# A change to a kernel

A Trainium2 kernel in raw Bass. Each change is traced through the code before it is run; then its result is given, and at the end why.

## The inputs

From the reference program:

~~~python
kernel_name = 'mk_conv_seq_d1_conv_nchw256_22ac59'
~~~

The reference program's inputs, by name, type and shape:

~~~text
x: float32 [8, 256, 56, 56]
L0_conv_xq_w: float32 [512, 128]
L0_conv_xq_b: float32 [512]
L0_conv_xk_w: float32 [512, 128]
L0_conv_xk_b: float32 [512]
L0_conv_xv_w: float32 [512, 128]
L0_conv_xv_b: float32 [512]
L0_conv_xp_w: float32 [128, 512]
L0_conv_xp_b: float32 [128]
L0_conv_rel_x: float32 [4, 3136]
L0_conv_yq_w: float32 [512, 128]
L0_conv_yq_b: float32 [512]
L0_conv_yk_w: float32 [512, 128]
L0_conv_yk_b: float32 [512]
L0_conv_yv_w: float32 [512, 128]
L0_conv_yv_b: float32 [512]
L0_conv_yp_w: float32 [128, 512]
L0_conv_yp_b: float32 [128]
L0_conv_rel_y: float32 [4, 3136]
L0_conv_cp_w: float32 [256, 256]
L0_conv_cp_b: float32 [256]
L0_conv_m1_w: float32 [512, 256]
L0_conv_m1_b: float32 [512]
L0_conv_m2_w: float32 [256, 512]
L0_conv_m2_b: float32 [256]
L0_conv_ls1: float32 [256, 1, 1]
L0_conv_ls2: float32 [256, 1, 1]
~~~

## The kernel

This version passes the check below. Parts that the changes do not touch are left out, as marked.

~~~python
from contextlib import ExitStack
import concourse.bass as bass
from concourse import mybir
F32 = mybir.dt.float32
F32R = mybir.dt.float32r
ALU = mybir.AluOpType
ACT = mybir.ActivationFunctionType
AX_X = mybir.AxisListType.X
P = 128
B, DIM, L = 8, 256, 56
HW = L * L
NH = 4
HALF = DIM // 2
HD = DIM // 2
SCALE = float(HD) ** -0.5
T = DIM // P
FT = 2 * DIM // P
SEQ = 4
ROWS = 2 * SEQ
BLK = ROWS * L
IMG = L // ROWS
BLOCKS = B * IMG
PHASES = BLOCKS
STEPS = 2 * PHASES
LQ = L // NH
PAIR = 2 * ROWS
PW = PAIR * LQ
PAD = 64
QR = PAD + L
QW = 2 * SEQ * L
LAG = 5
NCOL = 30
C_QB, C_VB, C_PB, C_CPB, C_M1B, C_M2B, C_LS1, C_LS2 = 0, 8, 16, 18, 20, 24, 26, 28
def attended(q):
    if q < 3:
        return 1, q
    if q > 53 or q % 2:
        return 0, (q - 3) // 2 if q <= 53 else q - 28
    return 1, q // 2 + 1
def axial_block_kernel(nc, xseq, xtok, xtail, wq, wk, wv, wpT, cpT, m1T, m2T, columns, ls_rows, rel_tiled, out):
    ctx = ExitStack()
    with ctx:
        def sb(name, shape, dt=F32):
            return ctx.enter_context(nc.sbuf_tensor(name, shape, dt))
        def bank(name):
            return ctx.enter_context(nc.psum_tensor(name, [P, 512], F32))
        def sem(name):
            return ctx.enter_context(nc.semaphore(name))
# ... lines 49 to 69 left out
        xt = sb("xt", [P, 2, SEQ, P])
        xt_hi = sb("xt_hi", [P, 2, SEQ, P], F32R)
        xt_lo = sb("xt_lo", [P, 2, SEQ, P], F32R)
        u = sb("u", [P, ROWS, NH, L])
        score = sb("score", [QR, 2, QW])
# ... lines 75 to 78 left out
        prob = sb("prob", [QR, 16, PAD])
        pt_hi = sb("pt_hi", [P, 2, 2, NH * L], F32R)
        pt_lo = sb("pt_lo", [P, 2, 2, NH * L], F32R)
        z_parts = sb("z_parts", [P, 2, 4, NH, 4, SEQ, LQ], F32R)
        z_hi, z_lo = z_parts[:, 0], z_parts[:, 1]
# ... lines 84 to 99 left out
        ps_s = ctx.enter_context(nc.psum_tensor("ps_s", [P, 2, 512], F32))
# ... lines 101 to 122 left out
        ohi_prep = sem("ohi_prep")
        olo_prep = sem("olo_prep")
        obias_done = sem("obias_done")
        obias_prep = sem("obias_prep")
# ... lines 127 to 152 left out
        pthi_made = sem("pthi_made")
        ptlo_made = sem("ptlo_made")
        z_done = sem("z_done")
        z0_out = sem("z0_out")
        z1_out = sem("z1_out")
        z0_lo_made = sem("z0_lo_made")
        z1_lo_made = sem("z1_lo_made")
        o_done = sem("o_done")
        o_half_out = sem("o_half_out")
# ... lines 162 to 185 left out
        nethi_late, netlo_late = (w[:, :, :, :].rearrange("p a b c -> p (a b c)")[:, 0:T * BLK]
                                  .rearrange("p (t n) -> p t n", t=T) for w in (xt_hi, xt_lo))
        x_tails = [x_tail, xs, xt[:, :, :, :].rearrange("p a b c -> p (a b c)")[:, 0:T * BLK]
                   .rearrange("p (t n) -> p t n", t=T)]
        AX_LATE = 0
        FIRST = PHASES - LAG - 1
        def tail_arrived(eng, c):
            if isinstance(c, int) and c > FIRST:
                turn, k = divmod(c - FIRST, 3)
                eng.wait_ge((tail_in, late_in, last_in)[k], 16 * (turn + (FIRST + 1 if k == 0 else 1)))
                return x_tails[k]
            eng.wait_ge(tail_in, 16 * c + 16)
            return x_tail
        def projected(c):
            if isinstance(c, int) and c > FIRST:
                return 8 * (PHASES - 2 + (c - FIRST) // 2) + 4
            return 8 * (c + LAG) + 4
        def known(v, least=1):
            return not isinstance(v, int) or v >= least
        def weighed(part, buf, k, sq):
            if buf == 0:
                return part[:, :, :, k].rearrange("p h m (s a) i -> p s h m (a i)", a=2)[:, sq]
            return part[:, k].rearrange("p m h (s a) i -> p s h m (a i)", a=2)[:, sq]
        def probs_of(ps):
            return ps[:, 0:QW].rearrange("p (n i m) -> p n m i", n=8, m=NH)
        def parity(part, h):
            return part[:, :, :, :].rearrange("p k a (g h c) -> p (k a g) h c", g=2, h=2)[:, :, h].rearrange(
                "p n (m i) -> p n m i", m=NH)
        def weighed_ps(kk, sq):
            return ps_z[2 * kk + sq][:, 0:2 * NH * L].rearrange("p (h m n) -> p h m n", h=NH, m=NH)
        def head(part, buf, h, m):
            if buf == 0:
                return part[:, h, m].rearrange("p c s i -> p c (s i)")
            return part[:, :, m, h].rearrange("p c s i -> p c (s i)")
        def head_parts(buf, h, m):
            if buf == 0:
                return z_parts[:, :, h, m].rearrange("p k c s i -> p k c (s i)")
            return z_parts[:, :, :, m, h].rearrange("p k c s i -> p k c (s i)")
        def y_rows(img, col, n):
            v = ay[:, :].rearrange("p (a h w) -> p a w h", a=2, h=L)
            return v[:, bass.ds(img, 1), bass.ds(col, n), :].rearrange("p a w h -> p (a w) h")
# ... lines 227 to 229 left out
            def load_weights(b, ws, sem_in):
                for w in ws:
                    src = (wq, wk, wv, wpT)[w]
                    sp.dma_start(stage[b][:, w], src[b].rearrange("(h d) c -> d h c", d=P)).then_inc(sem_in, 16)
            def load_rel(b):
                for h in range(NH):
                    w = 2 * L - 1
                    src = rel_tiled[b, h, L - 1:L - 1 + L * (w - 1)].rearrange("(i j) -> i j", j=w - 1)[:, 0:L]
                    at = PAD * (h % 2)
                    sp.dma_start(rel[at:at + L, b, h // 2, :], src).then_inc(rel_in[b], 16)
            def load_columns(hs, br, blk):
                src = xseq[br, bass.ds(blk, 1)].rearrange("b p n -> p (b n)")
                sp.dma_start(xs[:, hs, :], src).then_inc(xs_in[hs], 16)
            def load_rows(hs, br, blk):
                for sq in range(2):
                    src = xtok[br, bass.ds(blk, 1), sq].rearrange("b j n -> j (b n)")
                    dst = xt[PAD * sq:PAD * sq + L, hs].rearrange("p a c -> p (a c)")
                    sp.dma_start(dst, src).then_inc(xt_in[hs], 16)
            def load_tail(c, dst=x_tail, sem_in=tail_in):
                src = xtail[bass.ds(c, 1)].rearrange("b p n -> p (b n)")
                sp.dma_start(dst[:, :, :].rearrange("p t n -> p (t n)"), src).then_inc(sem_in, 16)
            def store(c, buf):
                for t in range(T):
                    sp.wait_ge(out_made, 2 * c + 3 + t)
                    dst = out[bass.ds(c, 1), :, t * BLK:(t + 1) * BLK].rearrange("b p n -> p (b n)")
                    sp.dma_start(dst, buf[:, t, :]).then_inc(stored[t], 16)
# ... lines 256 to 274 left out
            def rows(q, hs, br, blk):
                sp.wait_ge(xthi_made, 2 * q + hs + 1)
                sp.wait_ge(xtlo_made, 2 * q + hs + 1)
                load_rows(hs, br, blk)
            def columns_of(s, hs, br, blk):
                sp.wait_ge(xlo_made, s + 1)
                sp.wait_ge(s_done, s + 1)
                load_columns(hs, br, blk)
# ... lines 283 to 320 left out
        def _(pe):
# ... lines 322 to 326 left out
            def three(ps, w_hi, w_lo, a_hi, a_lo, first, last):
                mm(ps, w_lo, a_hi, start=first, stop=False)
                mm(ps, w_hi, a_lo, start=False, stop=False)
                return mm(ps, w_hi, a_hi, start=False, stop=last)
            def query_weights(n, b, bank):
                pe.wait_ge(vectors_in, 16)
                pe.wait_ge(qk_in[b], 32)
                for h in range(NH):
                    last = mm(bank[:, h * P:(h + 1) * P], st_q[b][:, h], st_k[b][:, h], start=True, stop=True)
                last.then_inc(u_prep, 1)
                for h in range(NH):
                    at = b * NH + h
                    last = mm(ps_mlp[1][:, at:at + 1], st_k[b][:, h], cols[:, C_QB + at:C_QB + at + 1],
                              start=True, stop=True)
                last.then_inc(u_prep, 1)
            def output_weight(b, h, bank):
                pe.wait_ge(vp_in[b], 32)
                mm(bank[:, :], st_v[b][:, h], st_p[b].rearrange("p m o -> p (m o)"),
                   start=True, stop=True).then_inc(o_prep, 1)
            def output_bias(b, bank):
                for m in range(NH):
                    last = mm(bank[:, 0:NH], st_p[b][:, m], cols[:, C_VB + b * NH:C_VB + (b + 1) * NH],
                              start=(m == 0), stop=(m == NH - 1))
                last.then_inc(obias_done, 1)
            def first_query(hs, br, h):
                pe.wait_ge(xhi_made[hs], 1)
                pe.wait_ge(xlo_made, hs + 1)
                three(ps_first[hs][h][:, 0:BLK], u_hi[:, br, h], u_lo[:, br, h], x_hi[:, hs, :], x_lo[:, hs, :],
                      True, True).then_inc(u_done, 1)
            def second_branch(q, hs):
                b = 1 - BR0
                if q == 0 and hs == 0:
                    pe.wait_ge(olo_prep, NH)
                    pe.wait_ge(obias_prep, 1)
                    query_weights(1, b, ps_mlp[0])
                if q in (1, 2):
                    n = 2 * (q - 1) + hs
                    if n < 2:
                        pe.wait_ge(ulo_prep, 2 * T)
                    else:
                        pe.wait_ge(olo_prep, NH + n - 1)
                    output_weight(b, n, ps_mlp[n % 2])
                    if n == NH - 1:
                        pe.wait_ge(olo_prep, 2 * NH - 1)
                        output_bias(b, ps_mlp[0])
            def scores(s, hs):
                pe.wait_ge(u_out, 4 * s + 4)
                for kk in range(2):
                    for pair in range(2):
                        for hp in range(2):
                            for sq in range(2):
                                n = 4 * kk + 2 * sq + pair
                                at = ((kk * 2 + pair) * 2 + sq) * L
                                for h in range(2):
                                    last = mm(ps_s[PAD * h:PAD * h + L, hp, at:at + L], u[:, n, 2 * hp + h, :],
                                              xs[:, hs, n * L:(n + 1) * L], start=True, stop=True)
                last.then_inc(s_done, 1)
            def probs_t(s):
                pe.wait_ge(prob_made, s + 1)
                if known(s):
                    pe.wait_ge(z0_out, 2 * s)
                    pe.wait_ge(z1_out, 2 * s)
                    pe.wait_ge(z0_lo_made, 2 * s)
                    pe.wait_ge(z1_lo_made, 2 * s)
                pe.sem_inc(turned, 1)
                last = [None, None]
                for n in range(8):
                    first = 8 * (n % 2) + 2 * (n // 2)
                    for h in range(2):
                        rows = slice(PAD * h, PAD * h + L)
                        last[h] = nc.tensor.transpose(ps_pt[h][:, n * L:(n + 1) * L],
                                                      prob[rows, first:first + 2, :].rearrange("p s j -> p (s j)"),
                                                      ident[rows, rows])
                for h in range(2):
                    last[h].then_inc(pt_done, 1)
            def weigh(s, hs):
                pe.wait_ge(xthi_made, s + 1)
                pe.wait_ge(xtlo_made, s + 1)
                pe.wait_ge(pthi_made, 2 * s + 2)
                pe.wait_ge(ptlo_made, 2 * s + 2)
                for kk in (1, 0):
                    if kk == 0 and known(s):
                        pe.wait_ge(o_out, 4 * s)
                    for pair in range(2):
                        for n, (x_part, p_part) in enumerate(((xt_lo, pt_hi), (xt_hi, pt_lo), (xt_hi, pt_hi))):
                            for sq in range(2):
                                at = slice(PAD * sq, PAD * sq + L)
                                to = ps_z[2 * kk + sq][:, 0:2 * NH * L].rearrange("p (n a i) -> p n a i", a=2, i=LQ)
                                last = mm(to[:, :, pair, :], x_part[at, hs, 2 * kk + pair, :],
                                          p_part[at, kk, pair, :].rearrange("p (n i) -> p n i", i=LQ),
                                          start=(n == 0), stop=(n == 2))
                    last.then_inc(z_done, 1)
            def query(q, hs, br, h):
                s = 2 * q + hs
                pe.wait_ge(xhi_made[hs], q + 1)
                pe.wait_ge(xlo_made, s + 1)
                if known(s):
                    if h < 2:
                        pe.wait_ge(added, s)
                    else:
                        pe.wait_ge(u_out, 4 * s + h - 1)
                elif h >= 2:
                    pe.wait_ge(u_out, h - 1)
                three(ps_un[h % 2][:, 0:BLK], u_hi[:, br, h], u_lo[:, br, h], x_hi[:, hs, :], x_lo[:, hs, :],
                      True, True).then_inc(u_done, 1)
            def project(s, hs, br, h, buf):
                pe.wait_ge(z0_out, 2 * s + 2)
                pe.wait_ge(z1_out, 2 * s + 2)
                pe.wait_ge(z0_lo_made, 2 * s + 2)
                pe.wait_ge(z1_lo_made, 2 * s + 2)
                both = ps_o[h % 2][:, 0:2 * PW].rearrange("p (k c n) -> p k c n", k=2, c=4)
                for m in range(NH):
                    mm(both, o_hi[:, br, h, m], head_parts(buf, h, m), start=(m == 0), stop=False)
                for m in range(NH):
                    last = mm(both[:, 0], o_lo[:, br, h, m], head(z_hi, buf, h, m), start=False, stop=(m == NH - 1))
                last.then_inc(o_done, 1)
            def compress_part(ps, t, i, hi, lo):
                return three(ps[:, 0:BLK], cp_hi[:, i, t * P:(t + 1) * P], cp_lo[:, i, t * P:(t + 1) * P],
                             hi[:, i, :], lo[:, i, :], i == 0, i == T - 1)
            def compress(c):
                for t in range(T):
                    pe.wait_ge(out_made, 2 * c + 1 + t)
                for t in range(T):
                    for i in range(T):
                        if t == 0:
                            pe.wait_ge(cpinhi_made, 2 * c + 3 + i)
                            pe.wait_ge((cpinlo_x_made, cpinlo_y_made)[i], c + 1)
                        last = compress_part(ps_mlp[t], t, i, mo[:, 0:2], mo[:, 2:4])
                    last.then_inc(cp_done, 1)
            def expand_tile(c, ps, t, hi, lo):
                for i in range(T):
                    if t == 0:
                        pe.wait_ge(nethi_made, 2 * c + 1 + i)
                        pe.wait_ge(netlo_made, 2 * c + 1 + i)
                    last = three(ps[:, 0:BLK], m1_hi[:, i, t * P:(t + 1) * P], m1_lo[:, i, t * P:(t + 1) * P],
                                 hi[:, i, :], lo[:, i, :], i == 0, i == T - 1)
                last.then_inc(m1_done, 1)
            def expand(c, tiles):
                for t in tiles:
                    if t >= 2:
                        pe.wait_ge(hid_made, 4 * c + t - 1)
                    else:
                        pe.wait_ge(net_made, 2 * c + 1 + t)
                    expand_tile(c, ps_mlp[t % 2], t, mo[:, 0:2], mo[:, 2:4])
            def contract_tile(c, ps, t, late=False):
                for i in range(FT):
                    if late and t == 0:
                        pe.wait_ge(late_hi_made, 4 * (c - FIRST) + i + 1)
                        if i == 2:
                            pe.wait_ge(late_lo2_made, c - FIRST + 1)
                        else:
                            pe.wait_ge(late_lo_made, 3 * (c - FIRST) + min(i, 2) + 1)
                    if not late and t == 0:
                        pe.wait_ge(hidhi_made, 3 * c + 3 + max(i, 1))
                        if i < 2:
                            pe.wait_ge(hidlo_a_made, c + 2)
                        else:
                            pe.wait_ge(hidlo_b_made, 2 * c + 1 + i)
                    last = three(ps[:, 0:BLK], m2_hi[:, i, t * P:(t + 1) * P], m2_lo[:, i, t * P:(t + 1) * P],
                                 hid_hi[:, i, :], hid_lo[:, i, :], i == 0, i == FT - 1)
                last.then_inc(m2_done, 1)
            def contract(c, t):
                pe.wait_ge(hid_made, 4 * c + 3 + t)
                contract_tile(c, ps_mlp[t], t)
            def phase(q, cur, prev, later, c=None, buf=0):
                s = 2 * q
                scores(s + 1, 1)
# ... lines 494 to 527 left out
                if isinstance(q, int) and q in (0, 3):
                    pe.wait_ge(olo_prep, NH if q == 0 else 2 * NH)
                project(s, 1, cur[0], 0, buf)
                if c is not None and not (isinstance(c, int) and c == FIRST):
                    compress(c)
                project(s, 1, cur[0], 1, buf)
                if later is not None:
                    probs_t(s + 1)
                if isinstance(c, int) and c == FIRST:
                    late_compress(c)
            def late_compress(c):
                if c > FIRST:
                    pe.wait_ge(net_made, 2 * c)
                else:
                    pe.wait_ge(z0_out, 2 * STEPS)
                    pe.wait_ge(z1_out, 2 * STEPS)
                    pe.wait_ge(z0_lo_made, 2 * STEPS)
                    pe.wait_ge(z1_lo_made, 2 * STEPS)
                for i in range(T):
                    pe.wait_ge(cpinhi_made, 2 * c + 3 + i)
# ... lines 548 to 564 left out
            for h in range(NH):
                first_query(1, br0, h)
            pe.wait_ge(olo_prep, 1)
            output_bias(br0, ps_mlp[0])
            for h in range(2, NH):
# ... lines 570 to 593 left out
            for c in range(FIRST, BLOCKS):
                for t in range(FT):
                    if c > FIRST:
                        pe.wait_ge(hid_made, 4 * c - 3 + t)
                    elif t < 2:
                        pe.wait_ge(out_made, 2 * c + 1 + t)
                    expand_tile(c, ps_hid[t], t, nethi_late, netlo_late)
# ... lines 601 to 606 left out
        @block.scalar
        def _(act):
            act.dma_start(cols[:, :], columns).then_inc(vectors_in, 16)
            act.sem_inc(cpinhi_made, 2)
            act.sem_inc(o_half_out, 4)
            act.sem_inc(o_out, 4)
            def query_weights_out(n, b, bank):
                act.wait_ge(u_prep, 2 * n + 1)
                nc.scalar.activation(u_hi[:, b].rearrange("p h c -> p (h c)"), bank[:, :], ACT.Copy,
                                     scale=SCALE).then_inc(uhi_prep, 1)
            def output_weight_out(n, b, h, bank):
                act.wait_ge(o_prep, n + 1)
                nc.scalar.activation(o_hi[:, b, h].rearrange("p m o -> p (m o)"), bank[:, :],
                                     ACT.Copy).then_inc(ohi_prep, 1)
            def second_branch(q, hs):
                if q == 0 and hs == 0:
                    query_weights_out(1, 1 - BR0, ps_mlp[0])
                if q in (1, 2):
                    n = 2 * (q - 1) + hs
                    output_weight_out(NH + n, 1 - BR0, n, ps_mlp[n % 2])
            def query_out(s, h, br, bank=None):
                act.wait_ge(u_done, 4 * s + h + 1)
                if known(s):
                    act.wait_ge(s_done, s)
                bank = ps_un[h % 2] if bank is None else bank
                nc.scalar.activation(u[:, :, h, :], bank[:, 0:BLK].rearrange("p (s i) -> p s i", i=L),
                                     ACT.Identity, bias=u_bias[:, br, h:h + 1]).then_inc(u_out, 1)
            def columns_hi(q, hs):
                act.wait_ge(xs_in[hs], 16 * q + 16)
                act.wait_ge(u_done, 8 * q + 4 * hs - 4)
                nc.scalar.activation(x_hi[:, hs, :], xs[:, hs, :], ACT.Copy).then_inc(xhi_made[hs], 1)
            def rows_hi(q, hs):
                act.wait_ge(xt_in[hs], 32 * q + 32)
                if known(q):
                    act.wait_ge(z_done, 4 * q + 2 * hs - 2)
                nc.scalar.activation(xt_hi[:, hs].rearrange("p a c -> p (a c)"),
                                     xt[:, hs].rearrange("p a c -> p (a c)"), ACT.Copy).then_inc(xthi_made, 1)
            def exps(s):
                act.wait_ge(shifted, s + 1)
                if known(s):
                    act.wait_ge(prob_made, s)
                nc.scalar.activation(expd[:, :, :].rearrange("p h n -> p (h n)"),
                                     score[:, :, :].rearrange("p h n -> p (h n)"), ACT.Exp).then_inc(exped, 1)
            def probs_hi(s):
                for h in range(2):
                    act.wait_ge(pt_done, 2 * s + h + 1)
                    if known(s):
                        act.wait_ge(z_done, 2 * s)
                    nc.scalar.activation(parity(pt_hi, h), probs_of(ps_pt[h]), ACT.Copy).then_inc(pthi_made, 1)
            def z_out(s, hs, buf):
                for n, kk in enumerate((1, 0)):
                    act.wait_ge(z_done, 2 * s + n + 1)
                    if known(s):
                        act.wait_ge(o_done, 2 * s)
                    for sq, made in ((0, z0_out), (1, z1_out)):
                        nc.scalar.activation(weighed(z_hi, buf, 2 * hs + kk, sq), weighed_ps(kk, sq),
                                             ACT.Copy).then_inc(made, 1)
            def project_out(s, k, br, pair):
                act.wait_ge(o_done, 2 * s + k % 2 + 1)
                if br == 0:
                    if isinstance(pair, int) and pair == BLOCKS // 2 - 1:
                        act.wait_ge(cpin_y_made, 14 + IMG * (B - 1))
                        dst = ay[:, AX_LATE:AX_LATE + 2 * BLK]
                    else:
                        if known(pair, 2):
                            act.wait_ge(cpin_x_made, 2 * pair - 2)
                        dst = ax[:, bass.ds(pair % 2 * 2 * BLK, 2 * BLK)]
                    dst = dst.rearrange("p (s n i) -> p n s i", n=NH, i=LQ)[:, k]
                for e in range(2):
                    src = ps_o[k % 2][:, e * PW // 2:(e + 1) * PW // 2].rearrange("p (s i) -> p s i", i=LQ)
                    if br == 0:
                        to = dst[:, e * ROWS:(e + 1) * ROWS, :]
                    else:
                        blk = 2 * pair + e
                        if known(blk // IMG, 2):
                            act.wait_ge(cpin_y_made, IMG * (blk // IMG) + 7)
                        to = y_rows(blk // IMG % 2, blk % IMG * ROWS, ROWS)
                        to = to.rearrange("p s (n i) -> p n s i", n=NH)[:, k]
                    nc.scalar.activation(to, src, ACT.Identity, bias=o_bias[:, br, k:k + 1]).then_inc(o_half_out, 1)
            def split_cpin(c, t, src, dst):
                act.wait_ge((cpin_x_made, cpin_y_made)[t], (0, 14)[t] + c + 1)
                if dst is mo:
                    act.wait_ge(m1_done, 4 * c + 4)
                else:
                    act.wait_ge(u_done, 4 * STEPS)
                    act.wait_ge(cp_done, 2 * c + 2)
                nc.scalar.activation(dst[:, t, :], src[:, t, :], ACT.Copy).then_inc(cpinhi_made, 1)
            def hidden(c, t, ps):
                if t == 0 and isinstance(c, int) and c > FIRST:
                    act.wait_ge(late_hi_made, 4 * (c - FIRST))
                    act.wait_ge(late_lo_made, 3 * (c - FIRST))
                    act.wait_ge(late_lo2_made, c - FIRST)
                elif t == 0:
                    act.wait_ge(hidhi_made, 3 * c + 3)
                    act.wait_ge(hidlo_a_made, c + 1)
                    act.wait_ge(hidlo_b_made, 2 * c + 2)
                act.wait_ge(m1_done, 4 * c + t + 5)
                nc.scalar.activation(hid[:, t, :], ps[:, 0:BLK], ACT.Gelu,
                                     bias=cols[:, C_M1B + t:C_M1B + t + 1]).then_inc(hid_made, 1)
            def phase(q, cur, prev, later, after, c=None, buf=0):
                s = 2 * q
                z_out(s, 0, buf)
                if later is not None:
                    query_out(s + 2, 0, later[0])
                    query_out(s + 2, 1, later[0])
                exps(s + 1)
                if c is not None and known(c):
                    nc.scalar.activation(warm[:, :], cols[:, 0:1], ACT.Gelu)
                    hidden(c - 1, 0, ps_mlp[0])
                if later is not None:
                    query_out(s + 2, 2, later[0])
                if c is not None and known(c):
                    hidden(c - 1, 1, ps_mlp[1])
                if later is not None:
                    query_out(s + 2, 3, later[0])
                if isinstance(q, int) and q < 3:
                    second_branch(q, 0)
                if prev is not None:
                    project_out(s, 2, *prev)
                    project_out(s, 3, *prev)
                if c is not None and known(c):
                    hidden(c - 1, 2, ps_mlp[0])
                probs_hi(s + 1)
                if c is not None and known(c):
                    hidden(c - 1, 3, ps_mlp[1])
                    nc.scalar.activation(warm[:, :], cols[:, 0:1], ACT.Exp)
                s = 2 * q + 1
                z_out(s, 1, buf)
                if later is not None:
                    query_out(s + 2, 0, later[0])
                    query_out(s + 2, 1, later[0])
                if c is not None:
                    dsts = (cpin_late, cphi_late) if isinstance(c, int) and c == FIRST else (hid, mo)
                    split_cpin(c, 0, *dsts)
                    split_cpin(c, 1, *dsts)
                if later is not None:
                    exps(s + 1)
                    query_out(s + 2, 2, later[0])
                    query_out(s + 2, 3, later[0])
                    if isinstance(q, int) and q < 3:
                        second_branch(q, 1)
                    rows_hi(q + 1, 0)
                    if after:
                        columns_hi(q + 2, 0)
                    rows_hi(q + 1, 1)
                project_out(s, 0, *cur)
                if later is not None:
                    probs_hi(s + 1)
                project_out(s, 1, *cur)
            br0 = attended(0)[0]
            query_weights_out(0, br0, ps_z[0])
            act.wait_ge(ulo_prep, 2)
            for h in range(NH):
                query_out(0, h, br0, ps_first[0][h])
            rows_hi(0, 0)
            rows_hi(0, 1)
            for h in range(2):
                output_weight_out(h, br0, h, ps_ow[h])
            query_out(1, 0, br0, ps_first[1][0])
            exps(0)
            for h in range(1, NH):
                query_out(1, h, br0, ps_first[1][h])
            for h in range(2, NH):
                output_weight_out(h, br0, h, ps_ow[h])
            probs_hi(0)
            columns_hi(1, 0)
            act.wait_ge(obias_prep, 1)
            for q in range(7):
                if q == 2:
                    act.wait_ge(ulo_prep, 2 * T)
                if q == 3:
                    act.wait_ge(obias_prep, T)
                    act.wait_ge(mlp_lo_prep, 3)
                phase(q, attended(q), attended(q - 1) if q else None, attended(q + 1), True,
                      q - LAG if q >= LAG else None, q % 2)
            with act.Fori(0, 23) as i:
                phase(2 * i + 7, (0, i + 2), (1, i + 4), (1, i + 5), True, 2 * i + 2, 1)
                phase(2 * i + 8, (1, i + 5), (0, i + 2), (0, i + 3), True, 2 * i + 3, 0)
            for q in range(53, PHASES):
                phase(q, attended(q), attended(q - 1), attended(q + 1) if q + 1 < PHASES else None, q + 2 < PHASES,
                      q - LAG, q % 2)
            for k in (2, 3):
                project_out(STEPS, k, *attended(PHASES - 1))
            nc.scalar.activation(warm[:, :], cols[:, 0:1], ACT.Gelu)
            for c in range(FIRST, BLOCKS):
                if c + 1 < BLOCKS:
                    for t in range(T):
                        split_cpin(c + 1, t, cpin_late, cphi_late)
                for t in range(FT):
                    hidden(c, t, ps_hid[t])
        @block.vector
        def _(dve):
            nc.vector.memset(rel[:, :, :, :], 0.0).then_inc(gaps_zeroed, 1)
            nc.vector.memset(xt[:, :, :, :], 0.0).then_inc(pads_zeroed, 1)
            nc.vector.memset(prob[:, :, L:PAD], 0.0).then_inc(pads_zeroed, 1)
            dve.sem_inc(cpin_y_made, 14)
            dve.sem_inc(hidhi_made, 3)
            dve.sem_inc(hidlo_a_made, 1)
            dve.sem_inc(out_made, 2)
            for t in range(T):
                dve.sem_inc(stored[t], 16)
            def query_weights_lo(n, b, bank):
                dve.wait_ge(uhi_prep, n + 1)
                nc.vector.scalar_tensor_tensor(out=u_lo[:, b].rearrange("p h c -> p (h c)"), in0=bank[:, :],
                                               scalar=SCALE, in1=u_hi[:, b].rearrange("p h c -> p (h c)").bitcast(F32),
                                               op0=ALU.mult, op1=ALU.subtract).then_inc(ulo_prep, 1)
                dve.wait_ge(u_prep, 2 * n + 2)
                nc.vector.tensor_scalar(u_bias[:, b, :], ps_mlp[1][:, b * NH:(b + 1) * NH], SCALE, None,
                                        ALU.mult).then_inc(ulo_prep, 1)
            def output_weight_lo(n, b, h, bank):
                dve.wait_ge(ohi_prep, n + 1)
                nc.vector.tensor_tensor(o_lo[:, b, h].rearrange("p m o -> p (m o)"), bank[:, :],
                                        o_hi[:, b, h].rearrange("p m o -> p (m o)").bitcast(F32),
                                        ALU.subtract).then_inc(olo_prep, 1)
            def output_bias_out(n, b, bank):
                dve.wait_ge(obias_done, n + 1)
                nc.vector.tensor_scalar(o_bias[:, b, :], bank[:, 0:NH], cols[:, C_PB + b:C_PB + b + 1], None,
                                        ALU.add).then_inc(obias_prep, 1)
            def second_branch(q, hs):
                if q == 0 and hs == 0:
                    query_weights_lo(1, 1 - BR0, ps_mlp[0])
                if q in (1, 2):
                    n = 2 * (q - 1) + hs
                    output_weight_lo(NH + n, 1 - BR0, n, ps_mlp[n % 2])
                    if n == NH - 1:
                        output_bias_out(1, 1 - BR0, ps_mlp[0])
            def columns_hi(q, hs):
                dve.wait_ge(xs_in[hs], 16 * q + 16)
                if known(q):
                    dve.wait_ge(u_done, 8 * q + 4 * hs - 4)
                nc.vector.tensor_copy(x_hi[:, hs, :], xs[:, hs, :]).then_inc(xhi_made[hs], 1)
            def softmax_a(s, br):
                dve.wait_ge(s_done, s + 1)
                if known(s):
                    dve.wait_ge(exped, s)
                nc.vector.tensor_tensor(score[:, :, :].rearrange("p h (n j) -> p h n j", j=L),
                                        ps_s[0:QR, :, 0:QW].rearrange("p h (n j) -> p h n j", j=L),
                                        rel[:, br].unsqueeze(2).to_broadcast([QR, 2, 8, L]),
                                        ALU.add).then_inc(added, 1)
                dve.wait_ge(added, s + 1)
                nc.vector.tensor_reduce(row_max[:, :], score[:, :, :].rearrange("p h (n j) -> p (h n) j", j=L), AX_X,
                                        ALU.max).then_inc(maxed, 1)
                dve.wait_ge(maxed, s + 1)
                rows_of = score[:, :, :].rearrange("p h (n j) -> p (h n) j", j=L)
                nc.vector.tensor_tensor(rows_of, rows_of, row_max[:, :].unsqueeze(2).to_broadcast([QR, 16, L]),
                                        ALU.subtract).then_inc(shifted, 1)
            def softmax_b(s):
                row_sums(s)
                row_products(s)
            def row_sums(s):
                dve.wait_ge(exped, s + 1)
                rows_of = expd[:, :, :].rearrange("p h (n j) -> p (h n) j", j=L)
                nc.vector.tensor_reduce(row_sum[:, :], rows_of, AX_X, ALU.add).then_inc(summed, 1)
                dve.wait_ge(summed, s + 1)
                if known(s):
                    dve.wait_ge(prob_made, s)
                nc.vector.reciprocal(row_rec[:, :], row_sum[:, :]).then_inc(inverted, 1)
            def row_products(s):
                rows_of = expd[:, :, :].rearrange("p h (n j) -> p (h n) j", j=L)
                dve.wait_ge(inverted, s + 1)
                if known(s):
                    dve.wait_ge(pt_done, 2 * s)
                nc.vector.tensor_tensor(prob[:, :, 0:L], rows_of, row_rec[:, :].unsqueeze(2).to_broadcast([QR, 16, L]),
                                        ALU.mult).then_inc(prob_made, 1)
            def probs_lo(s):
                for h in range(2):
                    dve.wait_ge(pthi_made, 2 * s + h + 1)
                    if known(s):
                        dve.wait_ge(z_done, 2 * s)
                    nc.vector.tensor_tensor(parity(pt_lo, h), probs_of(ps_pt[h]), parity(pt_hi, h).bitcast(F32),
                                            ALU.subtract).then_inc(ptlo_made, 1)
            def weighed_lo(s, hs, buf):
                for n, kk in enumerate((1, 0)):
                    for sq, hi, made in ((0, z0_out, z0_lo_made), (1, z1_out, z1_lo_made)):
                        dve.wait_ge(hi, 2 * s + n + 1)
                        nc.vector.tensor_tensor(weighed(z_lo, buf, 2 * hs + kk, sq), weighed_ps(kk, sq),
                                                weighed(z_hi, buf, 2 * hs + kk, sq).bitcast(F32),
                                                ALU.subtract).then_inc(made, 1)
            def add_low(s, k, br, pair):
                dve.wait_ge(o_half_out, 4 * s + 2 * (k % 2) + 2)
                for e in range(2):
                    src = ps_o[k % 2][:, PW + e * PW // 2:PW + (e + 1) * PW // 2].rearrange("p (s i) -> p s i", i=LQ)
                    if br == 0 and isinstance(pair, int) and pair == BLOCKS // 2 - 1:
                        to = ay[:, AX_LATE + e * BLK:AX_LATE + (e + 1) * BLK].rearrange("p (s x) -> p s x", s=ROWS)
                    elif br == 0:
                        to = ax[:, bass.ds(pair % 2 * 2 * BLK + e * BLK, BLK)].rearrange("p (s x) -> p s x", s=ROWS)
                    else:
                        blk = 2 * pair + e
                        to = y_rows(blk // IMG % 2, blk % IMG * ROWS, ROWS)
                    to = to.rearrange("p s (n i) -> p n s i", n=NH)[:, k]
                    nc.vector.tensor_tensor(to, src, to, ALU.add).then_inc(o_out, 1)
            def add_input_y(c, dst):
                dve.wait_ge(o_out, projected(c))
                held = tail_arrived(dve, c)
                if dst is hid:
                    dve.wait_ge(hidlo_a_made, c + 1)
                else:
                    dve.wait_ge(s_done, STEPS)
                    dve.wait_ge(cpinhi_made, 2 * c + 2)
                    dve.wait_ge(cpinlo_y_made, c)
                at = c % IMG * BLK + c // IMG % 2 * HW
                nc.vector.tensor_tensor(dst[:, 1, :], ay[:, bass.ds(at, BLK)], held[:, 1, :],
                                        ALU.add).then_inc(cpin_y_made, 1)
            def split_cpin_y(c, src, hi, lo):
                dve.wait_ge(cpinhi_made, 2 * c + 4)
                nc.vector.tensor_tensor(lo[:, 1, :], src[:, 1, :], hi[:, 1, :].bitcast(F32),
                                        ALU.subtract).then_inc(cpinlo_y_made, 1)
            def add_net(c, dst, banks, stores, hi):
                for t in range(T):
                    dve.wait_ge(cp_done, 2 * c + t + 3)
                    dve.wait_ge(stored[t], stores)
                    held = tail_arrived(dve, c)
                    nc.vector.scalar_tensor_tensor(out=dst[:, t, :], in0=banks[t][:, 0:BLK],
                                                   scalar=cp_bias[:, t:t + 1], in1=held[:, t, :],
                                                   op0=ALU.add, op1=ALU.add).then_inc(net_made, 1)
                dve.wait_ge(cp_done, 2 * c + 4)
                dve.wait_ge(m1_done, 4 * c + 4)
                for t in range(T):
                    dve.wait_ge(net_made, 2 * c + 1 + t)
                    nc.vector.tensor_copy(hi[:, t, :], dst[:, t, :]).then_inc(nethi_made, 1)
            def hidden_hi(c, t, n):
                dve.wait_ge(m2_done, 2 * c + 2)
                dve.wait_ge(hid_made, 4 * c + t + n)
                nc.vector.tensor_copy(hid_hi[:, t:t + n, :].rearrange("p t n -> p (t n)"),
                                      hid[:, t:t + n, :].rearrange("p t n -> p (t n)")).then_inc(hidhi_made, 1)
            def hidden_lo(c):
                dve.wait_ge(hidhi_made, 3 * c + 4)
                nc.vector.tensor_tensor(hid_lo[:, 0:2, :].rearrange("p t n -> p (t n)"),
                                        hid[:, 0:2, :].rearrange("p t n -> p (t n)"),
                                        hid_hi[:, 0:2, :].rearrange("p t n -> p (t n)").bitcast(F32),
                                        ALU.subtract).then_inc(hidlo_a_made, 1)
            def late_hidden_hi(c, t):
                dve.wait_ge(m2_done, 2 * c + 2)
                dve.wait_ge(hid_made, 4 * c + t + 1)
                nc.vector.tensor_copy(hid_hi[:, t, :], hid[:, t, :]).then_inc(late_hi_made, 1)
            def late_hidden_lo(c, t):
                dve.wait_ge(late_hi_made, 4 * (c - FIRST) + t + 1)
                nc.vector.tensor_tensor(hid_lo[:, t, :], hid[:, t, :], hid_hi[:, t, :].bitcast(F32),
                                        ALU.subtract).then_inc(late_lo_made, 1)
            def add_out(c, t, dst, banks):
                dve.wait_ge(m2_done, 2 * c + t + 3)
                nc.vector.scalar_tensor_tensor(out=dst[:, t, :], in0=banks[t][:, 0:BLK],
                                               scalar=m2_bias[:, t:t + 1], in1=dst[:, t, :],
                                               op0=ALU.add, op1=ALU.add).then_inc(out_made, 1)
            def phase(q, cur, prev, later, c=None, buf=0):
                s = 2 * q
                softmax_a(s + 1, cur[0])
                weighed_lo(s, 0, buf)
                softmax_b(s + 1)
                if isinstance(q, int) and q < 3:
                    second_branch(q, 0)
                if later is not None:
                    columns_hi(q + 1, 1)
                if prev is not None:
                    add_low(s, 2, *prev)
                    add_low(s, 3, *prev)
                if c is not None and known(c):
                    hidden_hi(c - 1, 0, 2)
                    hidden_lo(c - 1)
                    hidden_hi(c - 1, 2, 1)
                probs_lo(s + 1)
                if c is not None and known(c):
                    hidden_hi(c - 1, 3, 1)
                s = 2 * q + 1
                late = isinstance(c, int) and c == FIRST
                if isinstance(q, int) and q == 2:
                    dve.wait_ge(rel_in[1 - BR0], 16 * NH)
                if later is not None:
                    softmax_a(s + 1, later[0])
                if c is not None:
                    add_input_y(c, cpin_late if late else hid)
                weighed_lo(s, 1, buf)
                if c is not None and known(c):
                    add_out(c - 1, 0, nets[0], ps_mlp)
                if c is not None:
                    if late:
                        split_cpin_y(c, cpin_late, cphi_late, cplo_late)
                    else:
                        split_cpin_y(c, hid, mo[:, 0:2], mo[:, 2:4])
                if later is not None:
                    row_sums(s + 1)
                if c is not None and known(c):
                    add_out(c - 1, 1, nets[0], ps_mlp)
                if later is not None:
                    row_products(s + 1)
                if isinstance(q, int) and q < 3:
                    second_branch(q, 1)
                add_low(s, 0, *cur)
                if c is not None and not late:
                    add_net(c, nets[0], ps_mlp, 16 * c + 16, mo[:, 0:2])
                if later is not None:
                    probs_lo(s + 1)
                add_low(s, 1, *cur)
            columns_hi(0, 0)
            query_weights_lo(0, BR0, ps_z[0])
            columns_hi(0, 1)
            dve.wait_ge(vectors_in, 16)
            nc.vector.tensor_tensor(cp_bias[:, :], cols[:, C_CPB:C_CPB + T], cols[:, C_LS1:C_LS1 + T],
                                    ALU.mult).then_inc(bias_prep, 1)
            nc.vector.tensor_tensor(m2_bias[:, :], cols[:, C_M2B:C_M2B + T], cols[:, C_LS2:C_LS2 + T],
                                    ALU.mult).then_inc(bias_prep, 1)
            dve.wait_ge(rel_in[BR0], 16 * NH)
            softmax_a(0, BR0)
            output_weight_lo(0, BR0, 0, ps_ow[0])
            softmax_b(0)
            for n in range(1, NH):
                output_weight_lo(n, BR0, n, ps_ow[n])
            output_bias_out(0, BR0, ps_mlp[0])
            probs_lo(0)
            dve.wait_ge(bias_prep, 2)
            for q in range(7):
                if q == LAG:
                    dve.wait_ge(mlp_lo_prep, 3)
                phase(q, attended(q), attended(q - 1) if q else None, attended(q + 1), q - LAG if q >= LAG else None,
                      q % 2)
            with dve.Fori(0, 23) as i:
                phase(2 * i + 7, (0, i + 2), (1, i + 4), (1, i + 5), 2 * i + 2, 1)
                phase(2 * i + 8, (1, i + 5), (0, i + 2), (0, i + 3), 2 * i + 3, 0)
            for q in range(53, PHASES):
                phase(q, attended(q), attended(q - 1), attended(q + 1) if q + 1 < PHASES else None, q - LAG, q % 2)
            dve.wait_ge(z_done, 2 * STEPS)
            add_net(FIRST, nets[1], ps_cp, 16 * FIRST, nethi_late)
            for k in (2, 3):
                add_low(STEPS, k, *attended(PHASES - 1))
            add_input_y(FIRST + 1, cpin_late)
            for c in range(FIRST, BLOCKS):
                mine = (c - FIRST + 1) % 2
                if c + 1 < BLOCKS:
                    split_cpin_y(c + 1, cpin_late, cphi_late, cplo_late)
                if c > FIRST:
                    add_out(c - 1, 1, nets[1 - mine], ps_out)
                if c + 2 < BLOCKS:
                    add_input_y(c + 2, cpin_late)
                for t in range(FT):
                    late_hidden_hi(c, t)
                    if t != 2:
                        late_hidden_lo(c, t)
                if c + 1 < BLOCKS:
                    add_net(c + 1, nets[1 - mine], ps_cp, 16 * c + 16, nethi_late)
                add_out(c, 0, nets[mine], ps_out)
            add_out(BLOCKS - 1, 1, nets[(BLOCKS - FIRST) % 2], ps_out)
        @block.gpsimd
        def _(pool):
# ... lines 1050 to 1054 left out
            def columns_lo(q, hs):
                pool.wait_ge(xhi_made[hs], q + 1)
                nc.gpsimd.tensor_tensor(x_lo[:, hs, :], xs[:, hs, :], x_hi[:, hs, :].bitcast(F32),
                                        ALU.subtract).then_inc(xlo_made, 1)
            def rows_lo(j, hs):
                pool.wait_ge(xthi_made, j + 1)
                nc.gpsimd.tensor_tensor(xt_lo[:, hs].rearrange("p a c -> p (a c)"),
                                        xt[:, hs].rearrange("p a c -> p (a c)"),
                                        xt_hi[:, hs].rearrange("p a c -> p (a c)").bitcast(F32),
                                        ALU.subtract).then_inc(xtlo_made, 1)
            def scale_mlp(n):
                pool.wait_ge(mlp_in, 16 * 5)
                w = (st_cp, st_m2)[n]
                nc.gpsimd.tensor_tensor(w, w, ls_bc[:, n, :].unsqueeze(1).to_broadcast([P, w.shape[1], DIM]),
                                        ALU.mult).then_inc(mlp_scaled, 1)
            parts = ((st_cp, cp_hi, cp_lo), (st_m1, m1_hi, m1_lo), (st_m2, m2_hi, m2_lo))
            def split_mlp(n):
                w, hi, lo = parts[n]
                pool.wait_ge(mlp_scaled, 2)
                nc.gpsimd.tensor_copy(hi[:, :, :], w).then_inc(mlp_hi_prep, 1)
                pool.wait_ge(mlp_hi_prep, n + 1)
                nc.gpsimd.tensor_tensor(lo[:, :, :], w, hi[:, :, :].bitcast(F32),
                                        ALU.subtract).then_inc(mlp_lo_prep, 1)
            def add_input_x(c, dst):
# ... lines 1079 to 1091 left out
                nc.gpsimd.tensor_tensor(dst[:, 0, :], src, held[:, 0, :], ALU.add).then_inc(cpin_x_made, 1)
            def split_cpin_x(c, src, hi, lo):
                pool.wait_ge(cpinhi_made, 2 * c + 3)
                nc.gpsimd.tensor_tensor(lo[:, 0, :], src[:, 0, :], hi[:, 0, :].bitcast(F32),
                                        ALU.subtract).then_inc(cpinlo_x_made, 1)
            def split_net(c, src, hi, lo):
                for t in range(T):
                    pool.wait_ge(nethi_made, 2 * c + 1 + t)
                    nc.gpsimd.tensor_tensor(lo[:, t, :], src[:, t, :], hi[:, t, :].bitcast(F32),
                                            ALU.subtract).then_inc(netlo_made, 1)
            def split_hidden(c, t):
                pool.wait_ge(hidhi_made, 3 * c + 3 + t)
                nc.gpsimd.tensor_tensor(hid_lo[:, t, :], hid[:, t, :], hid_hi[:, t, :].bitcast(F32),
                                        ALU.subtract).then_inc(hidlo_b_made, 1)
            def late_hidden_lo(c, t):
                pool.wait_ge(late_hi_made, 4 * (c - FIRST) + t + 1)
                nc.gpsimd.tensor_tensor(hid_lo[:, t, :], hid[:, t, :], hid_hi[:, t, :].bitcast(F32),
                                        ALU.subtract).then_inc(late_lo2_made, 1)
# ... lines 1110 to 1157 left out
def kernel(**inputs):
# ... lines 1159 to 1162 left out
    def columns(v):
        return v.reshape(-1, P).T
# ... lines 1165 to 1174 left out
    arrays = {
# ... lines 1176 to 1187 left out
        "rel_tiled": np.tile(rel_rows, (1, 1, L)),
# ... lines 1189 to 1191 left out
    args = [nc.dram_tensor(k, v.shape, mybir.dt.from_np(v.dtype), kind="ExternalInput").ap() for k, v in arrays.items()]
    o = nc.dram_tensor("out", (BLOCKS, P, T * BLK), F32, kind="ExternalOutput").ap()
# ... lines 1194 to 1198 left out
~~~

## The check

Each version is built for the chip and then run in the instruction-level simulator with its race detector on. The run must end, and the outputs must be finite and agree with the reference within bounds. A version can fail by a data race, a semaphore race, a deadlock, NaN or inf, wrong values, a read of memory that it has not written, or a refusal by the build. The simulator fills memory that was never written with NaN and refuses most reads of bytes that still belong to an earlier tile. The race detector takes semaphore waits and drains, with what follows from them, as order. Queue order serves between TensorE's matmuls and transposes, except in the row-tile case below; on another engine it does not order a compute instruction's write after an earlier compute instruction's read, whatever the distance. It also counts as data races, when nothing orders them, two engines on one PSUM bank and 32-partition quadrant, reads included; two matmuls from different row tiles of one tiling mode into one bank and quadrant; and two Pool instructions in which different Q7 cores both read or both write the same 16 partitions, the cores being counted from each operand's start partition. A wait on an engine's compute instruction covers its earlier compute instructions. Most reads of SBUF or PSUM bytes last written under another tensor's name are refused, padding included.

## Change 1, to the kernel above

~~~diff
--- before.py
+++ after.py
@@ -403,12 +403,13 @@
                 pe.wait_ge(xthi_made, s + 1)
                 pe.wait_ge(xtlo_made, s + 1)
                 pe.wait_ge(pthi_made, 2 * s + 2)
-                pe.wait_ge(ptlo_made, 2 * s + 2)
                 for kk in (1, 0):
                     if kk == 0 and known(s):
                         pe.wait_ge(o_out, 4 * s)
                     for pair in range(2):
-                        for n, (x_part, p_part) in enumerate(((xt_lo, pt_hi), (xt_hi, pt_lo), (xt_hi, pt_hi))):
+                        for n, (x_part, p_part) in enumerate(((xt_lo, pt_hi), (xt_hi, pt_hi), (xt_hi, pt_lo))):
+                            if (kk, pair, n) == (1, 0, 2):
+                                pe.wait_ge(ptlo_made, 2 * s + 2)
                             for sq in range(2):
                                 at = slice(PAD * sq, PAD * sq + L)
                                 to = ps_z[2 * kk + sq][:, 0:2 * NH * L].rearrange("p (n a i) -> p n a i", a=2, i=LQ)
~~~

### Trace

1. One hunk, in the TensorE function `weigh(s, hs)`.
 - `pe.wait_ge(ptlo_made, 2 * s + 2)` leaves the head of the function.
 - The product order becomes `xt_lo*pt_hi`, `xt_hi*pt_hi`, `xt_hi*pt_lo`.
 - The wait returns under `(kk, pair, n) == (1, 0, 2)`.
 - Touched: `xt_hi`, `xt_lo`, `pt_hi`, `pt_lo`, the banks `ps_z[0..3]` and the semaphore `ptlo_made`. Shapes and indices keep their values.

2. Does any matmul read `pt_lo` before the wait? Trips run kk=1 pair 0 n=0 (2 matmuls, sq 0 and 1), n=1 (2 matmuls), then the wait, then n=2. Only n=2 reads `pt_lo`. Later pairs and kk=0 follow on the same queue, so data arrival is covered for s=0 (value 2), s=50 (102) and s=111 (224).

3. Is the accumulation still right? `start=(n == 0)` and `stop=(n == 2)` go by position, so n=0 still overwrites and n=1, 2 add. Pair 1's start clears bits in a bank whose pair 0 group is already finished. The sum is the same three products, so this closes.

4. What else did the wait cover? `probs_lo(s)` on VectorE waits for `pthi_made` at 2s+1 and 2s+2, reads `probs_of(ps_pt[h])`, and increments `ptlo_made`. So `ptlo_made` >= 2s+2 also said that VectorE had finished reading both `ps_pt` banks. Four matmuls into `ps_z[2]` and `ps_z[3]` now come before that. The question is whether `ps_pt` lies in those banks.

5. The lines that define `ps_pt` and `ps_z` are left out, so the printed waits must place them. PSUM has 8 banks. `ps_s` is [P, 2, 512] F32, two banks. `ps_z[2 * kk + sq]` needs four banks, since each accumulates over 448 columns. `ps_mlp` is a pair in use throughout the steady phases. That is 2+4+2 = 8, so `ps_pt`, `ps_o` and `ps_un` must lie in some of these.

6. `ps_un`: `query` waits on `added` for h<2, the semaphore of the VectorE instruction that reads `ps_s`, which fits the `ps_s` banks. `ps_o`: `weigh` waits `o_out >= 4*s` only for kk=0, and `o_out` is incremented by `add_low`, the last reader of `ps_o`; that places `ps_o` in `ps_z[0]` and `ps_z[1]`.

7. `ps_pt` in the `ps_o` banks? At the end of `phase`, `project(s, 1, cur[0], 0, buf)` and `project(..., 1, buf)` fill `ps_o`, and `probs_t(s + 1)` follows with waits on `prob_made` and the z semaphores only. `add_low(s, 0)` comes after `row_products` on VectorE, so `prob_made` does not cover it. The transposes would overwrite unread results; ruled out.

8. In `ps_mlp`? `compress(c)` fills those banks just before `probs_t(s + 1)`, and `add_net` reads them after `row_products`; nothing in `probs_t` waits for it. Ruled out. In `ps_s`? The next phase opens with `scores(s + 1, 1)`, which waits only on `u_out`, and ScalarE's `query_out` calls come before `probs_hi` there, so an unread `ps_pt` would be overwritten. Ruled out as well.

9. That leaves `ps_z[2]` and `ps_z[3]`. It agrees with `probs_t` waiting for all four z semaphores at 2s, the readers of `ps_z`, and with kk=1 having no wait of its own beyond the two `pt*_made` ones.

10. Follow s=0. `pthi_made` reaches 2 after ScalarE's second copy. That same value releases VectorE's `probs_lo(0)` for h=1, reading the second `ps_pt` bank, and releases TensorE. With `xthi_made` and `xtlo_made` at 1, TensorE issues n=0 sq=0 and sq=1 with start=True into all 128 partitions of the two banks. Nothing orders those writes after VectorE's reads. In the middle and last steps the values are 2s+2 with the same gap. PSUM notes in the Trainium skill say that a TensorE write beside a VectorE read in one bank and quadrant collides whichever columns they touch.

11. Does another wait close it? VectorE's earlier `weighed_lo(s-1)` is covered through `probs_t`'s z waits, but `probs_lo(s)` follows the transposes and signals only `ptlo_made`. Only the moved wait covers it, and it now stands after the overwrites. ScalarE's reads stay covered by `pthi_made`.

12. Weighing: operands and sums stay sound, no count can stall, and no semaphore changes its increments. The one fault is an unordered overwrite of `ps_pt` by the first kk=1 matmuls, met in the first step on every schedule. The forecast is a data race; the left-out bank aliases are the remaining doubt.

Verdict before the run: it fails with a data race (chance of passing: 6 in 100).

### Result

The version failed with a data race.

~~~text
PsumBankConflict: PSUM bank conflict (core 0): PE WRITE(ps_z2) and the earlier DVE READ(ps_z2) both use PSUM bank 4, partitions 0-31, and nothing orders them: the earlier instruction is DVE instruction #21 and engine PE is only synchronized with DVE instructions through #16.
Prior Instruction I-6556 : DVE TensorTensor wait:S[pthi_made]>=1 out=[dt.float32r@pt_lo_set:[[896, 128], [112, 8], [1, 56]]] in=[dt.float32@ps_z2_set:[[512, 128], [56, 8], [1, 4], [4, 14]], dt.float32@pt_hi_set:[[896, 128], [112, 8], [1, 56]]] op=AluOpType.subtract  update:S[ptlo_made]++1
Current Instruction I-667 :  PE Matmult wait:S[pthi_made]>=2 out=[dt.float32@ps_z2_set:[[512, 128], [28, 16], [1, 14]]] in=[dt.float32r@pt_hi_set+448:[[896, 56], [1, 224]], dt.float32r@xt_lo_set+256:[[1024, 56], [1, 128]]] start_tensor_calc=True stop_tensor_calc=False tile_size=(64, 128) tile_position=(0, 0) 
~~~

## Why change 1 failed

Another version passed the same check. Against the failing version (the hunks that bear on the fault; 5 others are left out):

~~~diff
--- before.py
+++ after.py
@@ -403,12 +403,14 @@
                 pe.wait_ge(xthi_made, s + 1)
                 pe.wait_ge(xtlo_made, s + 1)
                 pe.wait_ge(pthi_made, 2 * s + 2)
-                for kk in (1, 0):
+                for kk in range(2):
                     if kk == 0 and known(s):
                         pe.wait_ge(o_out, 4 * s)
+                    elif kk == 0:
+                        pe.wait_ge(olo_prep, NH)
                     for pair in range(2):
                         for n, (x_part, p_part) in enumerate(((xt_lo, pt_hi), (xt_hi, pt_hi), (xt_hi, pt_lo))):
-                            if (kk, pair, n) == (1, 0, 2):
+                            if (kk, pair, n) == (0, 0, 2):
                                 pe.wait_ge(ptlo_made, 2 * s + 2)
                             for sq in range(2):
                                 at = slice(PAD * sq, PAD * sq + L)
~~~

The transposed probabilities share a bank with `ps_z[2]` and, by the trace's inference, one with `ps_z[3]`: the message shows `probs_lo` reading its `probs_of(ps_pt[h])` operand as `ps_z2_set`, bank 4. In the passing kernel `weigh` first waits `ptlo_made >= 2 * s + 2`, so both VectorE reads are over before any product is written. The change lets four matmuls (kk=1, pair 0, n=0 and n=1, two `sq` each) go ahead of that wait.

The first of them, with `start_tensor_calc=True`, waits `pthi_made>=2`; VectorE's subtract waits `pthi_made>=1`. Nothing orders the two: PE is synchronized with DVE only through #16, and the read is #21.

The repair takes `for kk in range(2):` and moves the wait to `(kk, pair, n) == (0, 0, 2)`. The early products now go to `ps_z[0]` and `ps_z[1]`, and every kk=1 write follows the wait. kk=0 gets `pe.wait_ge(olo_prep, NH)` where `known(s)` is false. That is a cure, since the read really finishes before the overwrite.

The rule is in the message and in the PSUM page: a TensorE write and a VectorE read in one bank and quadrant collide. A chip would be exposed too, with wrong reads or error 1004 if they overlap, and with overwritten probabilities if the read comes late; not run.

The trace in hindsight. Steps 4 and 10 decided it: the wait also covered VectorE's reads, and the first kk=1 matmuls precede it.

Step 10 holds: one value of `pthi_made` releases `probs_lo(0)` for h=1 and TensorE, and the step leaves the writes unordered after VectorE's reads of both banks. The message's pair is the subtract waiting `pthi_made>=1`, so h=0, against the write to `ps_z2`; h=1's bank was not reported.

Step 12's "on every schedule" holds for the missing order, not for an actual overlap.

Steps 5 to 9 inferred the bank sharing from waits because the alias lines are left out. The result confirms it for `ps_z2`; `ps_z[3]` is likely but not named.

To carry over. When a wait on a producer is moved later past PSUM writes, check which banks that producer was still reading as input, under any alias, as well as where its output is first read.
